# A change to a kernel

A Trainium2 kernel in Tile for eight cores. Each change is traced through the code before it is run; then its result is given, and at the end why.

## The kernel

This version passes the check below.

~~~python
import math
import numpy as np
import concourse.bass as bass
import concourse.tile as tile
from concourse import mybir
F32 = mybir.dt.float32
BF = mybir.dt.bfloat16
I32 = mybir.dt.int32
U32 = mybir.dt.uint32
ALU = mybir.AluOpType
ACT = mybir.ActivationFunctionType
AX = mybir.AxisListType
PSUM = bass.MemoryType.PSUM
N_CORES = 8
B, S, D, H, E, I = 2, 2048, 256, 16, 8, 1024
HD = 16
QN = 512
NB = 4
KT = 16
CH = 3
EPS = 1e-5
LAMBDA_INIT = 0.8 - 0.6 * math.exp(-0.3 * 11)
def input_shard_spec():
    return {"L0_attn_x": ("core_a", None, None)}
def kernel(tc: tile.TileContext, ins: dict, outs: list) -> None:
    nc = tc.nc
    x = ins["L0_attn_x"]
    out = outs[0]
    g = {k.replace("L0_attn_", "").replace("L0_ffn_", ""): v for k, v in ins.items()}
    mask_np = np.zeros((128, 2), np.float32)
    for p in range(128):
        mask_np[p, (p // 16) % 2] = 1.0
    mask_d = nc.inline_tensor(mask_np, name="mask_c")
    sel_np = np.zeros((E, E, 128), np.float32)
    for e in range(E):
        sel_np[e, e, :] = 1.0 / 256.0
    sel_d = nc.inline_tensor(sel_np, name="sel_c")
    iota_d = nc.inline_tensor(np.tile(np.arange(8, dtype=np.float32), (128, 1)), name="iota_c")
    from contextlib import ExitStack
    with ExitStack() as st:
        cp = st.enter_context(tc.tile_pool(name="const", bufs=1))
        wp = st.enter_context(tc.tile_pool(name="work", bufs=2))
        pp = st.enter_context(tc.tile_pool(name="probs", bufs=4))
        psb = st.enter_context(tc.tile_pool(name="psb", bufs=2, space=PSUM))
        psa = st.enter_context(tc.tile_pool(name="psa", bufs=1, space=PSUM))
        psm = st.enter_context(tc.tile_pool(name="psm", bufs=1, space=PSUM))
        def big(nm):
            return psb.tile([128, CH * 512], F32, name=nm, tag="big")
        def misc(shape, dt=F32, nm="misc"):
            return psm.tile(shape, dt, name=nm, tag="misc")
        pid = nc.sync.partition_id()
        xg = []
        for j in range(4):
            t = cp.tile([128, 4, D], BF, name=f"xg{j}")
            off = ((pid + j) % 4) * 512
            nc.sync.dma_start(out=t[:], in_=x[0, bass.ds(off, 512), :].rearrange("(t p) d -> p t d", p=128))
            xg.append(t)
        identf = cp.tile([128, 128], F32, name="identf")
        nc.gpsimd.memset(identf[:], 0.0)
        nc.gpsimd.affine_select(out=identf[:], in_=identf[:], pattern=[[-1, 128]], compare_op=ALU.not_equal, fill=1.0, base=0, channel_multiplier=1)
        ident = cp.tile([128, 128], BF, name="ident")
        nc.vector.tensor_copy(out=ident[:], in_=identf[:])
        V = [cp.tile([128, 4, H, HD + 1], BF, name=f"v{j}") for j in range(4)]
        for j in range(4):
            nc.gpsimd.memset(V[j][:], 1.0)
        ones = cp.tile([128, 128], BF, name="ones")
        nc.gpsimd.memset(ones[:], 1.0)
        nhalf = cp.tile([128, 2], F32, name="nhalf")
        nc.gpsimd.memset(nhalf[:], -0.5)
        econ = cp.tile([128, 1], F32, name="econ")
        nc.gpsimd.memset(econ[:], math.e)
        mask = cp.tile([128, 2], F32, name="mask")
        nc.scalar.dma_start(out=mask[:], in_=mask_d[:, :])
        def load_w(nm, cols, eng):
            t = cp.tile([128, 2, cols], BF, name="w_" + nm)
            eng.dma_start(out=t[:], in_=g[nm][:, :].rearrange("(k p) c -> p k c", p=128))
            return t
        wq = load_w("Wq", 512, nc.scalar)
        wk = load_w("Wk", 512, nc.scalar)
        wv = load_w("Wv", 256, nc.scalar)
        wo = load_w("Wo", 256, nc.gpsimd)
        lam_in = cp.tile([128, 4, HD], BF, name="lam_in")
        for i, nm in enumerate(["lambda_q1", "lambda_k1", "lambda_q2", "lambda_k2"]):
            nc.gpsimd.dma_start(out=lam_in[:, i, :], in_=g[nm][None, :].broadcast_to([128, HD]))
        gam = cp.tile([128, D], BF, name="gam")
        nc.gpsimd.dma_start(out=gam[:], in_=g["gamma"][None, :].broadcast_to([128, D]))
        bet = cp.tile([128, D], BF, name="bet")
        nc.gpsimd.dma_start(out=bet[:], in_=g["beta"][None, :].broadcast_to([128, D]))
        rb = cp.tile([128, E], BF, name="rb")
        nc.gpsimd.dma_start(out=rb[:], in_=g["router_b"][None, :].broadcast_to([128, E]))
        iota = cp.tile([128, 8], F32, name="iota")
        nc.gpsimd.dma_start(out=iota[:], in_=iota_d[:, :])
        prm = cp.tile([32, D], BF, name="prm")
        nc.gpsimd.memset(prm[:], 0.0)
        nc.gpsimd.dma_start(out=prm[0:8, :], in_=g["ln_g"][:, :])
        nc.gpsimd.dma_start(out=prm[8:16, :], in_=g["ln_b"][:, :])
        nc.gpsimd.dma_start(out=prm[16:24, :], in_=g["router_w"][:, :])
        nc.gpsimd.dma_start(out=prm[24:25, :], in_=g["rn_g"][None, :])
        nc.gpsimd.dma_start(out=prm[25:26, :], in_=g["rn_b"][None, :])
        b1 = cp.tile([E, I], BF, name="b1")
        nc.gpsimd.dma_start(out=b1[:], in_=g["b1"][:, :])
        sel = cp.tile([E, E, 128], BF, name="sel")
        nc.gpsimd.dma_start(out=sel[:], in_=sel_d[:, :, :])
        b2 = cp.tile([E, D], BF, name="b2")
        nc.gpsimd.dma_start(out=b2[:], in_=g["b2"][:, :])
        w1 = []
        w2 = []
        for e in range(E):
            t = cp.tile([128, 2, I], BF, name=f"w1_{e}")
            nc.sync.dma_start(out=t[:], in_=g["w1"][e].rearrange("(k p) c -> p k c", p=128))
            w1.append(t)
        for e in range(E):
            t = cp.tile([128, 8, D], BF, name=f"w2_{e}")
            nc.sync.dma_start(out=t[:], in_=g["w2"][e].rearrange("(i p) d -> p i d", p=128))
            w2.append(t)
        xT = [cp.tile([128, 2, 512], BF, name=f"xT{j}") for j in range(4)]
        KTt = [[cp.tile([128, 512], BF, name=f"kt{m}_{j}") for j in range(4)] for m in range(4)]
        QZ = [cp.tile([128, 2, QN], BF, name=f"qz{m}") for m in range(4)]
        def transpose_x(j, split=False):
            ps = misc([128, 2, 512], BF, "xt_ps")
            for t in range(4):
                for k in range(2):
                    nc.tensor.transpose(ps[:, k, t * 128:(t + 1) * 128], xg[j][:, t, k * 128:(k + 1) * 128], ident[:])
            nc.vector.tensor_copy(out=xT[j][:], in_=ps[:])
        def q_mm(ps, m, c0, c1):
            for k in range(2):
                nc.tensor.matmul(ps, lhsT=wq[:, k, m * 128:(m + 1) * 128], rhs=xT[0][:, k, c0:c1], start=(k == 0), stop=(k == 1))
        def q_proj(m, c0, c1, ps):
            q_mm(ps, m, c0, c1)
            for s in range(2):
                nc.vector.tensor_scalar(out=QZ[m][:, s, c0:c1], in0=ps, scalar1=mask[:, s:s + 1], scalar2=None, op0=ALU.mult)
        def k_proj(ps, m, j, eng=None):
            for k in range(2):
                nc.tensor.matmul(ps, lhsT=wk[:, k, m * 128:(m + 1) * 128], rhs=xT[j][:, k, :], start=(k == 0), stop=(k == 1))
            if eng is None:
                nc.vector.tensor_copy(out=KTt[m][j][:], in_=ps)
            else:
                nc.scalar.copy(out=KTt[m][j][:], in_=ps)
        def v_proj(ps, j, h, act=False):
            for t in range(2):
                for k in range(2):
                    nc.tensor.matmul(ps[:, t * 256:(t + 1) * 256], lhsT=xT[j][:, k, (2 * h + t) * 128:(2 * h + t + 1) * 128], rhs=wv[:, k, :],
                                     start=(k == 0 and t == 0), stop=(k == 1), skip_group_check=True)
            dst = V[j][:, 2 * h:2 * h + 2, :, 0:HD]
            src = ps.rearrange("p (t h d) -> p t h d", t=2, h=H)
            if act:
                nc.scalar.copy(out=dst, in_=src)
            else:
                nc.vector.tensor_copy(out=dst, in_=src)
        transpose_x(0)
        q_proj(0, 0, 128, psa.tile([128, 512], F32, name="acc")[:, 0:128])
        k_proj(big("k0_ps")[:, 0:512], 0, 0, eng="act")
        def startup_piece(ci, ps):
            if ci == 0:
                v_proj(ps, 0, 0)
                transpose_x(1)
            elif ci == 1:
                v_proj(ps, 0, 1)
            elif ci == 2:
                k_proj(ps, 0, 1)
                transpose_x(2)
            elif ci == 3:
                v_proj(ps, 1, 0)
            elif ci == 4:
                v_proj(ps, 1, 1)
            elif ci == 5:
                k_proj(ps, 0, 2)
                transpose_x(3)
            elif ci == 6:
                v_proj(ps, 2, 0)
            elif ci == 7:
                v_proj(ps, 2, 1)
            elif ci == 8:
                k_proj(ps, 0, 3)
            elif ci == 9:
                v_proj(ps, 3, 0)
            elif ci == 10:
                v_proj(ps, 3, 1)
            elif ci == 11:
                q_proj(0, 128, 512, ps[:, 0:384])
            elif ci == 12:
                q_proj(1, 0, 512, ps)
        prod = wp.tile([128, 2, HD], F32, name="lprod")
        lsum = wp.tile([128, 2], F32, name="lsum")
        nlam = cp.tile([128, 1], F32, name="nlam")
        lv = lam_in[:].rearrange("p (a b) d -> p a b d", a=2)
        nc.vector.tensor_tensor(out=prod[:], in0=lv[:, :, 0, :], in1=lv[:, :, 1, :], op=ALU.mult)
        nc.vector.tensor_reduce(out=lsum[:], in_=prod[:], axis=AX.X, op=ALU.add)
        nc.scalar.activation(out=lsum[:], in_=lsum[:], func=ACT.Exp)
        nc.vector.tensor_tensor(out=nlam[:], in0=lsum[:, 1:2], in1=lsum[:, 0:1], op=ALU.subtract)
        nc.vector.tensor_scalar(out=nlam[:], in0=nlam[:], scalar1=-LAMBDA_INIT, scalar2=None, op0=ALU.add)
        prmT = cp.tile([128, 2, 32], F32, name="prmT")
        dgb = cp.tile([128, 2, E], F32, name="dgb")
        rwT = cp.tile([128, 2, E], F32, name="rwT")
        rbias = cp.tile([128, E], F32, name="rbias")
        def prep_params():
            ps = misc([128, 2, 32], BF, "prm_ps")
            for k in range(2):
                nc.tensor.transpose(ps[:, k, :], prm[:, k * 128:(k + 1) * 128], ident[0:32, 0:32])
            nc.vector.tensor_copy(out=prmT[:], in_=ps[:])
            nc.vector.tensor_tensor(out=dgb[:], in0=prmT[:, :, 8:16], in1=prmT[:, :, 0:8], op=ALU.subtract)
            nc.vector.tensor_scalar(out=dgb[:], in0=dgb[:], scalar1=1.0 / 256.0, scalar2=None, op0=ALU.mult)
            for k in range(2):
                nc.vector.tensor_scalar(out=rwT[:, k, :], in0=prmT[:, k, 16:24], scalar1=prmT[:, k, 24:25], scalar2=None, op0=ALU.mult)
            ps = misc([128, E], F32, "rb_ps")
            for k in range(2):
                bb = wp.tile([128, 128], F32, name="rnb_b")
                nc.vector.tensor_scalar(out=bb[:], in0=ones[:], scalar1=prmT[:, k, 25:26], scalar2=None, op0=ALU.mult)
                nc.tensor.matmul(ps[:], lhsT=bb[:], rhs=prmT[:, k, 16:24], start=(k == 0), stop=(k == 1))
            nc.vector.tensor_tensor(out=rbias[:], in0=ps[:], in1=rb[:], op=ALU.add)
            for b in range(NB):
                nc.gpsimd.tensor_tensor(out=xb[:, b, :], in0=xg[0][:, b, :], in1=bet[:], op=ALU.add)
        xb = cp.tile([128, NB, D], F32, name="xb")
        def prep_w1(e, h):
            ps = misc([128, 512], F32, "beta_ps")
            for k in range(2):
                bb = wp.tile([128, 128], BF, name="dgb_b")
                nc.vector.tensor_scalar(out=bb[:], in0=ones[:], scalar1=dgb[:, k, e:e + 1], scalar2=None, op0=ALU.mult)
                nc.tensor.matmul(ps[:], lhsT=bb[:], rhs=w1[e][:, k, h * 512:(h + 1) * 512], start=(k == 0), stop=False)
            nc.tensor.matmul(ps[:], lhsT=sel[:, e, :], rhs=b1[:, h * 512:(h + 1) * 512], start=False, stop=True)
            for k in range(2):
                sl = w1[e][:, k, h * 512:(h + 1) * 512]
                nc.vector.scalar_tensor_tensor(out=sl, in0=sl, scalar=prmT[:, k, e:e + 1], in1=ps[:], op0=ALU.mult, op1=ALU.add)
        def rsqrt(v, n):
            y = wp.tile([128, n], F32, name=f"rs_o{n}")
            nc.gpsimd.tensor_tensor(out=y[:], in0=v, in1=nhalf[:, 0:n], op=ALU.pow)
            return y[:]
        def stats(src):
            s6 = wp.tile([128, 6], F32, name="bn6")
            mv = wp.tile([128, 2], F32, name="bn2")
            nc.vector.bn_stats(out=s6[:], in_=src)
            nc.vector.bn_aggr(out=mv[:], in_=s6[:])
            return mv
        asb = [cp.tile([128, D], BF, name=f"asb{b}") for b in range(NB)]
        def finalize(b, m, acc):
            av = acc[:, 0:136].rearrange("p (u c) -> p u c", u=8)
            rec = wp.tile([128, 4, 2], F32, name="rec")
            nc.vector.reciprocal(out=rec[:].rearrange("p a b -> p (a b)"), in_=av[:, :, HD])
            nc.vector.tensor_scalar(out=rec[:, :, 1], in0=rec[:, :, 1], scalar1=nlam[:, 0:1], scalar2=None, op0=ALU.mult)
            tmp = wp.tile([128, 4, 2, HD], F32, name="atmp")
            nc.vector.tensor_tensor(out=tmp[:].rearrange("p a b d -> p (a b) d"), in0=av[:, :, 0:HD],
                                    in1=rec[:].rearrange("p a b -> p (a b)").unsqueeze(2).broadcast_to([128, 8, HD]), op=ALU.mult)
            nc.vector.tensor_tensor(out=asb[b][:, m * 64:(m + 1) * 64].rearrange("p (a d) -> p a d", a=4),
                                    in0=tmp[:, :, 0, :], in1=tmp[:, :, 1, :], op=ALU.add)
        xnT = [cp.tile([128, 2, 128], BF, name=f"xnT{b}") for b in range(NB)]
        comb = [cp.tile([128, E], F32, name=f"comb{b}") for b in range(NB)]
        yac = [cp.tile([128, D], F32, name=f"yac{b}") for b in range(NB)]
        hG = [cp.tile([128, 64, 128], BF, name=f"hG{b}") for b in range(1)]
        yout = [cp.tile([128, D], BF, name=f"yout{b}") for b in range(NB)]
        every = [cp.tile([128, N_CORES, D], BF, name=f"every{b}") for b in range(NB)]
        def post(b):
            ps = misc([128, 2, 128], BF, "at_ps")
            for k in range(2):
                nc.tensor.transpose(ps[:, k, :], asb[b][:, k * 128:(k + 1) * 128], ident[:])
            aT = wp.tile([128, 2, 128], BF, name="aT")
            nc.vector.tensor_copy(out=aT[:], in_=ps[:])
            ps = misc([128, D], F32, "wo_ps")
            for k in range(2):
                nc.tensor.matmul(ps[:], lhsT=aT[:, k, :], rhs=wo[:, k, :], start=(k == 0), stop=(k == 1))
            mv = stats(ps[:])
            ve = wp.tile([128, 1], F32, name="ve")
            nc.vector.tensor_scalar(out=ve[:], in0=mv[:, 1:2], scalar1=EPS, scalar2=None, op0=ALU.add)
            r = rsqrt(ve[:], 1)
            t = wp.tile([128, D], F32, name="ln_t")
            nc.vector.scalar_tensor_tensor(out=t[:], in0=ps[:], scalar=mv[:, 0:1], in1=gam[:], op0=ALU.subtract, op1=ALU.mult)
            y = wp.tile([128, D], F32, name="ln_y")
            nc.vector.scalar_tensor_tensor(out=y[:], in0=t[:], scalar=r, in1=xb[:, b, :], op0=ALU.mult, op1=ALU.add)
            mv = stats(y[:])
            vv = wp.tile([128, 2], F32, name="vv")
            nc.vector.tensor_scalar(out=vv[:, 0:1], in0=mv[:, 1:2], scalar1=1.0 + EPS, scalar2=EPS * EPS, op0=ALU.mult, op1=ALU.add)
            nc.vector.tensor_scalar(out=vv[:, 1:2], in0=mv[:, 1:2], scalar1=EPS, scalar2=None, op0=ALU.add)
            r = rsqrt(vv[:], 2)
            xn = wp.tile([128, D], F32, name="xn")
            nc.vector.tensor_scalar(out=xn[:], in0=y[:], scalar1=mv[:, 0:1], scalar2=r[:, 0:1], op0=ALU.subtract, op1=ALU.mult)
            hid = wp.tile([128, D], F32, name="hid")
            nc.gpsimd.tensor_scalar(out=hid[:], in0=y[:], scalar1=mv[:, 0:1], scalar2=r[:, 1:2], op0=ALU.subtract, op1=ALU.mult)
            ps = misc([128, 2, 128], F32, "xn_ps")
            for k in range(2):
                nc.tensor.transpose(ps[:, k, :], xn[:, k * 128:(k + 1) * 128], identf[:])
            nc.vector.tensor_scalar(out=xnT[b][:], in0=ps[:], scalar1=1.0, scalar2=None, op0=ALU.add)
            xnf = wp.tile([128, 2, 128], F32, name="xnf")
            nc.vector.tensor_copy(out=xnf[:], in_=ps[:])
            ps = misc([128, E], F32, "lg_ps")
            for k in range(2):
                nc.tensor.matmul(ps[:], lhsT=xnf[:, k, :], rhs=rwT[:, k, :], start=(k == 0), stop=(k == 1))
            lg = wp.tile([128, E], F32, name="lg")
            nc.vector.tensor_tensor(out=lg[:], in0=ps[:], in1=rbias[:], op=ALU.add)
            mx = wp.tile([128, 8], F32, name="mx")
            nc.vector.max(out=mx[:], in_=lg[:])
            ix = wp.tile([128, 8], U32, name="ix")
            nc.vector.max_index(out=ix[:], in_max=mx[:], in_values=lg[:])
            ixf = wp.tile([128, 8], F32, name="ixf")
            nc.vector.tensor_copy(out=ixf[:], in_=ix[:])
            ww = wp.tile([128, 2], F32, name="ww")
            nc.vector.tensor_tensor(out=ww[:, 1:2], in0=mx[:, 1:2], in1=mx[:, 0:1], op=ALU.subtract)
            nc.gpsimd.tensor_tensor(out=ww[:, 1:2], in0=econ[:], in1=ww[:, 1:2], op=ALU.pow)
            nc.vector.tensor_scalar(out=ww[:, 0:1], in0=ww[:, 1:2], scalar1=1.0, scalar2=None, op0=ALU.add)
            nc.vector.reciprocal(out=ww[:, 0:1], in_=ww[:, 0:1])
            nc.vector.tensor_tensor(out=ww[:, 1:2], in0=ww[:, 1:2], in1=ww[:, 0:1], op=ALU.mult)
            c2 = wp.tile([128, 8], F32, name="c2")
            nc.vector.tensor_scalar(out=comb[b][:], in0=iota[:], scalar1=ixf[:, 0:1], scalar2=ww[:, 0:1], op0=ALU.is_equal, op1=ALU.mult)
            nc.vector.tensor_scalar(out=c2[:], in0=iota[:], scalar1=ixf[:, 1:2], scalar2=ww[:, 1:2], op0=ALU.is_equal, op1=ALU.mult)
            nc.vector.tensor_tensor(out=comb[b][:], in0=comb[b][:], in1=c2[:], op=ALU.add)
            cb = wp.tile([128, E], BF, name="cb")
            nc.vector.tensor_copy(out=cb[:], in_=comb[b][:])
            ps = misc([E, 128], BF, "ct_ps")
            nc.tensor.transpose(ps[:], cb[:], ident[:])
            cT = wp.tile([E, 128], BF, name="cT")
            nc.vector.tensor_copy(out=cT[:], in_=ps[:])
            ps = misc([128, D], F32, "b2_ps")
            nc.tensor.matmul(ps[:], lhsT=cT[:], rhs=b2[:], start=True, stop=True)
            nc.vector.tensor_tensor(out=yac[b][:], in0=ps[:], in1=hid[:], op=ALU.add)
        def ffn1_chunk(b, c0):
            G = hG[0]
            c1 = min(64, c0 + 4 * CH)
            ps = big("g1_ps")
            for c in range(c0, c1):
                e, i = divmod(c, 8)
                for k in range(2):
                    nc.tensor.matmul(ps[:, (c - c0) * 128:(c - c0 + 1) * 128], lhsT=w1[e][:, k, i * 128:(i + 1) * 128],
                                     rhs=xnT[b][:, k, :], start=(k == 0 and (c - c0) % 4 == 0), stop=(k == 1), skip_group_check=True)
            nc.scalar.activation(out=G[:, c0:c1, :].rearrange("p c t -> p (c t)"), in_=ps[:, 0:(c1 - c0) * 128], func=ACT.Gelu)
            return c1
        def ffn1(b):
            c = 0
            while c < 64:
                c = ffn1_chunk(b, c)
        g2ps = {}
        def ffn2(b, e, half, alt=False):
            G = hG[0]
            if half == 0:
                g2ps[b, e] = psa.tile([128, 512], F32, name="acc")[:, 0:D] if alt else misc([128, D], F32, "g2_ps")[:]
            ps = g2ps[b, e]
            for i in range(4 * half, 4 * half + 4):
                nc.tensor.matmul(ps, lhsT=G[:, e * 8 + i, :], rhs=w2[e][:, i, :], start=(i == 0), stop=(i == 7))
            if half == 1:
                nc.vector.scalar_tensor_tensor(out=yac[b][:], in0=ps, scalar=comb[b][:, e:e + 1], in1=yac[b][:], op0=ALU.mult, op1=ALU.add)
        from concourse.kernels.custom_comms.mesh import tile_mesh_allgather_device
        of = out[:, :, :].rearrange("n s d -> (n s) d").rearrange("(r b p) d -> p r b d", p=128, b=NB)
        def final(b):
            mv = stats(yac[b][:])
            ve = wp.tile([128, 1], F32, name="ve2")
            nc.vector.tensor_scalar(out=ve[:], in0=mv[:, 1:2], scalar1=EPS, scalar2=None, op0=ALU.add)
            r = rsqrt(ve[:], 1)
            nc.vector.tensor_scalar(out=yout[b][:], in0=yac[b][:], scalar1=mv[:, 0:1], scalar2=r, op0=ALU.subtract, op1=ALU.mult)
            tile_mesh_allgather_device(tc, every[b][:], yout[b][:], "R p f -> S p R f", replica_groups=[list(range(N_CORES))])
            nc.sync.dma_start(out=of[:, :, b, :], in_=every[b][:])
        banks = [(b, m, kp, hh) for b in range(NB) for m in range(4) for kp in range(KT // 2) for hh in range(4)]
        NST = 32
        chunks = [banks[i:i + 2] for i in range(0, NST, 2)] + [banks[i:i + CH] for i in range(NST, len(banks), CH)]
        accs = {}
        def qk(ci):
            ps = big("s_ps")
            for r in range(2):
                for j, (b, m, kp, hh) in enumerate(chunks[ci]):
                    kt = 2 * kp + r
                    rows = slice(32 * hh, 32 * hh + 32)
                    nc.tensor.matmul(ps[:, j * 512 + r * 256:j * 512 + r * 256 + 256],
                                     lhsT=KTt[m][kt // 4][rows, (kt % 4) * 128:(kt % 4 + 1) * 128],
                                     rhs=QZ[m][rows, :, b * 128:(b + 1) * 128], start=(r == 0), stop=True, skip_group_check=True)
            if ci * 2 < NST:
                startup_piece(ci, ps[:, 1024:1536])
            return ps
        def exp(ci, ps):
            n = len(chunks[ci]) * 512
            p = pp.tile([128, CH * 512], BF, name="p_sb")
            nc.scalar.activation(out=p[:, 0:n], in_=ps[:, 0:n], func=ACT.Exp, scale=0.25)
            return p
        def av(ci, p):
            for j, (b, m, kp, hh) in enumerate(chunks[ci]):
                if (b, m) not in accs:
                    accs[(b, m)] = psa.tile([128, 512], F32, name="acc")
                acc = accs[(b, m)]
                h = m * 4 + hh
                for r in range(2):
                    kt = 2 * kp + r
                    for s in range(2):
                        u = 2 * hh + s
                        o = j * 512 + r * 256 + s * 128
                        nc.tensor.matmul(acc[:, u * 17:(u + 1) * 17], lhsT=p[:, o:o + 128],
                                         rhs=V[kt // 4][:, kt % 4, h, :], start=(kt == 0 and u == 0), stop=(kt == KT - 1), skip_group_check=True)
                if kp == KT // 2 - 1 and hh == 3:
                    finalize(b, m, acc)
        work = {}
        def at(ci, fn, *a):
            work.setdefault(ci, []).append((fn, a))
        def k_late(m, j):
            k_proj(misc([128, 512], F32, "k_ps")[:], m, j)
        def q_late(m):
            q_proj(m, 0, 512, misc([128, 512], F32, "q_ps")[:])
        n0 = NST // 2
        gl = 32.0 / CH
        for j in range(4):
            at(9 + j, k_late, 1, j)
        for m in range(2, 4):
            base = n0 + int((m - 2) * gl)
            at(base + 1, q_late, m)
            for j in range(4):
                at(base + 2 + 2 * j, k_late, m, j)
        at(n0 + 10, prep_params)
        for e in range(E):
            for h in range(2):
                at(n0 + 18 + (e * 2 + h) * 3 // 2, prep_w1, e, h)
        for b in range(NB - 1):
            base = n0 + int(((b + 1) * 4 - 1) * gl) + 3
            at(base, post, b)
            at(base + 12, ffn1, b)
            for e in range(E):
                at(base + 14 + 2 * e, ffn2, b, e, 0)
                at(base + 15 + 2 * e, ffn2, b, e, 1)
            at(base + 16 + 2 * E, final, b)
        n = len(chunks)
        pend = []
        s_ps = qk(0)
        for ci in range(n):
            p = exp(ci, s_ps)
            if ci + 1 < n:
                s_ps = qk(ci + 1)
            pend.append((ci, p))
            if len(pend) > 1:
                av(*pend.pop(0))
            for fn, a in work.get(ci, []):
                fn(*a)
        for pr in pend:
            av(*pr)
        b = NB - 1
        post(b)
        c, done = 0, 0
        while c < 64:
            c = ffn1_chunk(b, c)
            while done < (c - 12) // 8 or (c == 64 and done < E):
                ffn2(b, done, 0, alt=done % 2 == 1)
                ffn2(b, done, 1)
                done += 1
        final(b)
~~~

## The check

Each version is built for the chip and then run in the instruction-level simulator with its race detector on. The run must end, and the outputs must be finite and agree with the reference within bounds. A version can fail by a data race, a semaphore race, a deadlock, NaN or inf, wrong values, a read of memory that it has not written, or a refusal by the build. The simulator fills memory that was never written with NaN and refuses most reads of bytes that still belong to an earlier tile. Tile gives a tile its slot at its first write; tiles of one tag take their slots in the order in which the code first writes them, while other ready work may be reordered; a deadlock over slots is found when the kernel is built.

## Change 1, to the kernel above

~~~diff
--- before.py
+++ after.py
@@ -35,6 +35,10 @@
     for e in range(E):
         sel_np[e, e, :] = 1.0 / 256.0
     sel_d = nc.inline_tensor(sel_np, name="sel_c")
+    ind_np = np.zeros((128, 8), np.float32)
+    for p in range(128):
+        ind_np[p, p // 16] = 1.0
+    ind_d = nc.inline_tensor(ind_np, name="ind_c")
     iota_d = nc.inline_tensor(np.tile(np.arange(8, dtype=np.float32), (128, 1)), name="iota_c")
     from contextlib import ExitStack
     with ExitStack() as st:
@@ -44,6 +48,9 @@
         psb = st.enter_context(tc.tile_pool(name="psb", bufs=2, space=PSUM))
         psa = st.enter_context(tc.tile_pool(name="psa", bufs=1, space=PSUM))
         psm = st.enter_context(tc.tile_pool(name="psm", bufs=1, space=PSUM))
+        early = ExitStack()
+        ep = early.enter_context(tc.tile_pool(name="early", bufs=1))
+        ew = early.enter_context(tc.tile_pool(name="earlyw", bufs=2))
         def big(nm):
             return psb.tile([128, CH * 512], F32, name=nm, tag="big")
         def misc(shape, dt=F32, nm="misc"):
@@ -51,7 +58,7 @@
         pid = nc.sync.partition_id()
         xg = []
         for j in range(4):
-            t = cp.tile([128, 4, D], BF, name=f"xg{j}")
+            t = ep.tile([128, 4, D], BF, name=f"xg{j}")
             off = ((pid + j) % 4) * 512
             nc.sync.dma_start(out=t[:], in_=x[0, bass.ds(off, 512), :].rearrange("(t p) d -> p t d", p=128))
             xg.append(t)
@@ -62,7 +69,7 @@
         nc.vector.tensor_copy(out=ident[:], in_=identf[:])
         V = [cp.tile([128, 4, H, HD + 1], BF, name=f"v{j}") for j in range(4)]
         for j in range(4):
-            nc.gpsimd.memset(V[j][:], 1.0)
+            nc.gpsimd.memset(V[j][:, :, :, HD:HD + 1], 1.0)
         ones = cp.tile([128, 128], BF, name="ones")
         nc.gpsimd.memset(ones[:], 1.0)
         nhalf = cp.tile([128, 2], F32, name="nhalf")
@@ -71,38 +78,40 @@
         nc.gpsimd.memset(econ[:], math.e)
         mask = cp.tile([128, 2], F32, name="mask")
         nc.scalar.dma_start(out=mask[:], in_=mask_d[:, :])
-        def load_w(nm, cols, eng):
-            t = cp.tile([128, 2, cols], BF, name="w_" + nm)
+        def load_w(nm, cols, eng, pool):
+            t = pool.tile([128, 2, cols], BF, name="w_" + nm)
             eng.dma_start(out=t[:], in_=g[nm][:, :].rearrange("(k p) c -> p k c", p=128))
             return t
-        wq = load_w("Wq", 512, nc.scalar)
-        wk = load_w("Wk", 512, nc.scalar)
-        wv = load_w("Wv", 256, nc.scalar)
-        wo = load_w("Wo", 256, nc.gpsimd)
+        wk = load_w("Wk", 512, nc.scalar, ep)
+        wq = load_w("Wq", 512, nc.scalar, ep)
+        wv = load_w("Wv", 256, nc.scalar, ep)
         lam_in = cp.tile([128, 4, HD], BF, name="lam_in")
         for i, nm in enumerate(["lambda_q1", "lambda_k1", "lambda_q2", "lambda_k2"]):
-            nc.gpsimd.dma_start(out=lam_in[:, i, :], in_=g[nm][None, :].broadcast_to([128, HD]))
-        gam = cp.tile([128, D], BF, name="gam")
-        nc.gpsimd.dma_start(out=gam[:], in_=g["gamma"][None, :].broadcast_to([128, D]))
+            nc.sync.dma_start(out=lam_in[:, i, :], in_=g[nm][None, :].broadcast_to([128, HD]))
+        ind = cp.tile([128, 8], BF, name="ind")
+        nc.gpsimd.dma_start(out=ind[:], in_=ind_d[:, :])
         bet = cp.tile([128, D], BF, name="bet")
-        nc.gpsimd.dma_start(out=bet[:], in_=g["beta"][None, :].broadcast_to([128, D]))
-        rb = cp.tile([128, E], BF, name="rb")
-        nc.gpsimd.dma_start(out=rb[:], in_=g["router_b"][None, :].broadcast_to([128, E]))
-        iota = cp.tile([128, 8], F32, name="iota")
-        nc.gpsimd.dma_start(out=iota[:], in_=iota_d[:, :])
+        nc.sync.dma_start(out=bet[:], in_=g["beta"][None, :].broadcast_to([128, D]))
         prm = cp.tile([32, D], BF, name="prm")
         nc.gpsimd.memset(prm[:], 0.0)
-        nc.gpsimd.dma_start(out=prm[0:8, :], in_=g["ln_g"][:, :])
-        nc.gpsimd.dma_start(out=prm[8:16, :], in_=g["ln_b"][:, :])
-        nc.gpsimd.dma_start(out=prm[16:24, :], in_=g["router_w"][:, :])
-        nc.gpsimd.dma_start(out=prm[24:25, :], in_=g["rn_g"][None, :])
-        nc.gpsimd.dma_start(out=prm[25:26, :], in_=g["rn_b"][None, :])
+        nc.sync.dma_start(out=prm[0:8, :], in_=g["ln_g"][:, :])
+        nc.sync.dma_start(out=prm[8:16, :], in_=g["ln_b"][:, :])
+        nc.sync.dma_start(out=prm[16:24, :], in_=g["router_w"][:, :])
+        nc.sync.dma_start(out=prm[24:25, :], in_=g["rn_g"][None, :])
+        nc.sync.dma_start(out=prm[25:26, :], in_=g["rn_b"][None, :])
+        gam = cp.tile([128, D], BF, name="gam")
+        nc.sync.dma_start(out=gam[:], in_=g["gamma"][None, :].broadcast_to([128, D]))
+        rb = cp.tile([128, E], BF, name="rb")
+        nc.sync.dma_start(out=rb[:], in_=g["router_b"][None, :].broadcast_to([128, E]))
+        wo = load_w("Wo", 256, nc.sync, cp)
+        iota = cp.tile([128, 8], F32, name="iota")
+        nc.sync.dma_start(out=iota[:], in_=iota_d[:, :])
         b1 = cp.tile([E, I], BF, name="b1")
-        nc.gpsimd.dma_start(out=b1[:], in_=g["b1"][:, :])
+        nc.sync.dma_start(out=b1[:], in_=g["b1"][:, :])
         sel = cp.tile([E, E, 128], BF, name="sel")
         nc.gpsimd.dma_start(out=sel[:], in_=sel_d[:, :, :])
         b2 = cp.tile([E, D], BF, name="b2")
-        nc.gpsimd.dma_start(out=b2[:], in_=g["b2"][:, :])
+        nc.sync.dma_start(out=b2[:], in_=g["b2"][:, :])
         w1 = []
         w2 = []
         for e in range(E):
@@ -113,7 +122,8 @@
             t = cp.tile([128, 8, D], BF, name=f"w2_{e}")
             nc.sync.dma_start(out=t[:], in_=g["w2"][e].rearrange("(i p) d -> p i d", p=128))
             w2.append(t)
-        xT = [cp.tile([128, 2, 512], BF, name=f"xT{j}") for j in range(4)]
+        xT = [ep.tile([128, 2, 512], BF, name=f"xT{j}") for j in range(4)]
+        xb = cp.tile([128, NB, D], F32, name="xb")
         KTt = [[cp.tile([128, 512], BF, name=f"kt{m}_{j}") for j in range(4)] for m in range(4)]
         QZ = [cp.tile([128, 2, QN], BF, name=f"qz{m}") for m in range(4)]
         def transpose_x(j, split=False):
@@ -147,9 +157,11 @@
                 nc.scalar.copy(out=dst, in_=src)
             else:
                 nc.vector.tensor_copy(out=dst, in_=src)
+        ET = mybir.EngineType
+        st.enter_context(tc.manual_schedule(engines={ET.PE, ET.Activation, ET.DVE}))
         transpose_x(0)
+        k_proj(big("k0_ps")[:, 0:512], 0, 0, eng="act")
         q_proj(0, 0, 128, psa.tile([128, 512], F32, name="acc")[:, 0:128])
-        k_proj(big("k0_ps")[:, 0:512], 0, 0, eng="act")
         def startup_piece(ci, ps):
             if ci == 0:
                 v_proj(ps, 0, 0)
@@ -180,15 +192,16 @@
                 q_proj(0, 128, 512, ps[:, 0:384])
             elif ci == 12:
                 q_proj(1, 0, 512, ps)
-        prod = wp.tile([128, 2, HD], F32, name="lprod")
-        lsum = wp.tile([128, 2], F32, name="lsum")
         nlam = cp.tile([128, 1], F32, name="nlam")
-        lv = lam_in[:].rearrange("p (a b) d -> p a b d", a=2)
-        nc.vector.tensor_tensor(out=prod[:], in0=lv[:, :, 0, :], in1=lv[:, :, 1, :], op=ALU.mult)
-        nc.vector.tensor_reduce(out=lsum[:], in_=prod[:], axis=AX.X, op=ALU.add)
-        nc.scalar.activation(out=lsum[:], in_=lsum[:], func=ACT.Exp)
-        nc.vector.tensor_tensor(out=nlam[:], in0=lsum[:, 1:2], in1=lsum[:, 0:1], op=ALU.subtract)
-        nc.vector.tensor_scalar(out=nlam[:], in0=nlam[:], scalar1=-LAMBDA_INIT, scalar2=None, op0=ALU.add)
+        def lam_fn():
+            prod = wp.tile([128, 2, HD], F32, name="lprod")
+            lsum = wp.tile([128, 2], F32, name="lsum")
+            lv = lam_in[:].rearrange("p (a b) d -> p a b d", a=2)
+            nc.vector.tensor_tensor(out=prod[:], in0=lv[:, :, 0, :], in1=lv[:, :, 1, :], op=ALU.mult)
+            nc.vector.tensor_reduce(out=lsum[:], in_=prod[:], axis=AX.X, op=ALU.add)
+            nc.scalar.activation(out=lsum[:], in_=lsum[:], func=ACT.Exp)
+            nc.vector.tensor_tensor(out=nlam[:], in0=lsum[:, 1:2], in1=lsum[:, 0:1], op=ALU.subtract)
+            nc.vector.tensor_scalar(out=nlam[:], in0=nlam[:], scalar1=-LAMBDA_INIT, scalar2=None, op0=ALU.add)
         prmT = cp.tile([128, 2, 32], F32, name="prmT")
         dgb = cp.tile([128, 2, E], F32, name="dgb")
         rwT = cp.tile([128, 2, E], F32, name="rwT")
@@ -210,7 +223,6 @@
             nc.vector.tensor_tensor(out=rbias[:], in0=ps[:], in1=rb[:], op=ALU.add)
             for b in range(NB):
                 nc.gpsimd.tensor_tensor(out=xb[:, b, :], in0=xg[0][:, b, :], in1=bet[:], op=ALU.add)
-        xb = cp.tile([128, NB, D], F32, name="xb")
         def prep_w1(e, h):
             ps = misc([128, 512], F32, "beta_ps")
             for k in range(2):
@@ -242,18 +254,95 @@
                                     in1=rec[:].rearrange("p a b -> p (a b)").unsqueeze(2).broadcast_to([128, 8, HD]), op=ALU.mult)
             nc.vector.tensor_tensor(out=asb[b][:, m * 64:(m + 1) * 64].rearrange("p (a d) -> p a d", a=4),
                                     in0=tmp[:, :, 0, :], in1=tmp[:, :, 1, :], op=ALU.add)
-        xnT = [cp.tile([128, 2, 128], BF, name=f"xnT{b}") for b in range(NB)]
+        GROUPS = [(0, 1), (2,), (3,)]
+        GOF = {0: (0, 0), 1: (0, 1), 2: (1, 0), 3: (2, 0)}
+        xnT = [cp.tile([128, 2, 128 * len(gr)], BF, name=f"xnT{i}") for i, gr in enumerate(GROUPS)]
         comb = [cp.tile([128, E], F32, name=f"comb{b}") for b in range(NB)]
         yac = [cp.tile([128, D], F32, name=f"yac{b}") for b in range(NB)]
-        hG = [cp.tile([128, 64, 128], BF, name=f"hG{b}") for b in range(1)]
         yout = [cp.tile([128, D], BF, name=f"yout{b}") for b in range(NB)]
-        every = [cp.tile([128, N_CORES, D], BF, name=f"every{b}") for b in range(NB)]
-        def post(b):
+        aslow = [cp.tile([128, D], BF, name=f"aslow{b}") for b in range(NB)]
+        for b in range(NB):
+            nc.gpsimd.memset(aslow[b][:], 0.0)
+        red = cp.tile([8, 4, 8], F32, name="red")
+        flag = cp.tile([128, 1], I32, name="flag")
+        LIM = (4.0 * 60.0) ** 2
+        def g_sq(m, j):
+            ps = misc([8, 512], F32, "sq_ps")
+            if j < 4:
+                sq = ew.tile([128, 512], BF, name="ksq")
+                nc.gpsimd.tensor_tensor(out=sq[:], in0=KTt[m][j][:], in1=KTt[m][j][:], op=ALU.mult)
+                nc.tensor.matmul(ps[:], lhsT=ind[:], rhs=sq[:], start=True, stop=True)
+            else:
+                for s in range(2):
+                    sq = ew.tile([128, 512], BF, name="ksq")
+                    nc.gpsimd.tensor_tensor(out=sq[:], in0=QZ[m][:, s, :], in1=QZ[m][:, s, :], op=ALU.mult)
+                    nc.tensor.matmul(ps[:], lhsT=ind[:], rhs=sq[:], start=(s == 0), stop=(s == 1))
+            nc.vector.tensor_reduce(out=red[:, m, j:j + 1], in_=ps[:], axis=AX.X, op=ALU.max)
+        def g_flag():
+            bd = wp.tile([8, 4], F32, name="g_bd")
+            nc.vector.tensor_reduce(out=bd[:], in_=red[:, :, 0:4], axis=AX.X, op=ALU.max)
+            nc.vector.tensor_tensor(out=bd[:], in0=bd[:], in1=red[:, :, 4], op=ALU.mult)
+            nc.vector.tensor_scalar(out=bd[:], in0=bd[:], scalar1=LIM, scalar2=None, op0=ALU.is_le)
+            ok = wp.tile([8, 1], F32, name="g_ok")
+            nc.vector.tensor_reduce(out=ok[:], in_=bd[:], axis=AX.X, op=ALU.min)
+            nc.vector.tensor_scalar(out=ok[:], in0=ok[:], scalar1=-1.0, scalar2=1.0, op0=ALU.mult, op1=ALU.add)
+            un = wp.tile([8, 128], BF, name="g_un")
+            nc.vector.tensor_scalar(out=un[:], in0=ones[0:8, :], scalar1=ok[:, 0:1], scalar2=None, op0=ALU.mult)
+            ps = misc([128, 1], F32, "fl_ps")
+            nc.tensor.matmul(ps[:], lhsT=un[:], rhs=ones[0:8, 0:1], start=True, stop=True)
+            nc.vector.tensor_copy(out=flag[:], in_=ps[:])
+        def slow_head(ps, pt, b, m, hh, s, t0):
+            rows = slice(32 * hh, 32 * hh + 32)
+            h = m * 4 + hh
+            qs = QZ[m][rows, s, b * 128:(b + 1) * 128]
+            mx = wp.tile([128, 4], F32, name="sl_mx")
+            for j in range(4):
+                nc.tensor.matmul(ps[:, 0:512], lhsT=qs, rhs=KTt[m][j][rows, :], start=True, stop=True)
+                nc.vector.tensor_reduce(out=mx[:, j:j + 1], in_=ps[:, 0:512], axis=AX.X, op=ALU.max)
+            nm = wp.tile([128, 1], F32, name="sl_nm")
+            nc.vector.tensor_reduce(out=nm[:], in_=mx[:], axis=AX.X, op=ALU.max)
+            nc.vector.tensor_scalar(out=nm[:], in0=nm[:], scalar1=-0.25, scalar2=None, op0=ALU.mult)
+            o = ps[:, 1024:1024 + HD + 1]
+            for j in range(4):
+                nc.tensor.matmul(ps[:, 0:512], lhsT=qs, rhs=KTt[m][j][rows, :], start=True, stop=True)
+                p = wp.tile([128, 512], BF, name="sl_p")
+                nc.scalar.activation(out=p[:], in_=ps[:, 0:512], func=ACT.Exp, scale=0.25, bias=nm[:, 0:1])
+                for t in range(4):
+                    nc.tensor.transpose(pt[:, t * 128:(t + 1) * 128], p[:, t * 128:(t + 1) * 128], ident[:])
+                pT = wp.tile([128, 512], BF, name="sl_pT")
+                nc.vector.tensor_copy(out=pT[:], in_=pt[:])
+                for t in range(4):
+                    nc.tensor.matmul(o, lhsT=pT[:, t * 128:(t + 1) * 128], rhs=V[j][:, t, h, :], start=(j == 0 and t == 0), stop=(j == 3 and t == 3))
+            r = wp.tile([128, 1], F32, name="sl_r")
+            nc.vector.reciprocal(out=r[:], in_=ps[:, 1024 + HD:1024 + HD + 1])
+            if s == 0:
+                nc.vector.tensor_scalar(out=t0[:], in0=ps[:, 1024:1024 + HD], scalar1=r[:, 0:1], scalar2=None, op0=ALU.mult)
+            else:
+                nc.vector.tensor_scalar(out=r[:], in0=r[:], scalar1=nlam[:, 0:1], scalar2=None, op0=ALU.mult)
+                nc.vector.scalar_tensor_tensor(out=aslow[b][:, h * HD:(h + 1) * HD], in0=ps[:, 1024:1024 + HD], scalar=r[:, 0:1], in1=t0[:],
+                                               op0=ALU.mult, op1=ALU.add)
+        def g_if():
+            fv = nc.values_load(flag[0:1, 0:1], engines=[ET.PE, ET.Activation, ET.DVE])
+            ps = big("sl_ps")
+            pt = misc([128, 512], BF, "sl_pt")
+            with tc.If(fv > 0):
+                for b in range(NB):
+                    for m in range(4):
+                        for hh in range(4):
+                            t0 = wp.tile([128, HD], F32, name="sl_t0")
+                            for s in range(2):
+                                slow_head(ps, pt, b, m, hh, s, t0)
+        T = {}
+        def p0(b):
+            nc.vector.copy_predicated(out=asb[b][:], mask=flag[:].broadcast_to([128, D]), data=aslow[b][:])
             ps = misc([128, 2, 128], BF, "at_ps")
             for k in range(2):
                 nc.tensor.transpose(ps[:, k, :], asb[b][:, k * 128:(k + 1) * 128], ident[:])
             aT = wp.tile([128, 2, 128], BF, name="aT")
             nc.vector.tensor_copy(out=aT[:], in_=ps[:])
+            T[b] = [aT]
+        def p1(b):
+            aT, = T[b]
             ps = misc([128, D], F32, "wo_ps")
             for k in range(2):
                 nc.tensor.matmul(ps[:], lhsT=aT[:, k, :], rhs=wo[:, k, :], start=(k == 0), stop=(k == 1))
@@ -274,12 +363,19 @@
             nc.vector.tensor_scalar(out=xn[:], in0=y[:], scalar1=mv[:, 0:1], scalar2=r[:, 0:1], op0=ALU.subtract, op1=ALU.mult)
             hid = wp.tile([128, D], F32, name="hid")
             nc.gpsimd.tensor_scalar(out=hid[:], in0=y[:], scalar1=mv[:, 0:1], scalar2=r[:, 1:2], op0=ALU.subtract, op1=ALU.mult)
+            T[b] = [xn, hid]
+        def p2(b):
+            xn, hid = T[b]
+            gi, go = GOF[b]
             ps = misc([128, 2, 128], F32, "xn_ps")
             for k in range(2):
                 nc.tensor.transpose(ps[:, k, :], xn[:, k * 128:(k + 1) * 128], identf[:])
-            nc.vector.tensor_scalar(out=xnT[b][:], in0=ps[:], scalar1=1.0, scalar2=None, op0=ALU.add)
+            nc.vector.tensor_scalar(out=xnT[gi][:, :, go * 128:(go + 1) * 128], in0=ps[:], scalar1=1.0, scalar2=None, op0=ALU.add)
             xnf = wp.tile([128, 2, 128], F32, name="xnf")
             nc.vector.tensor_copy(out=xnf[:], in_=ps[:])
+            T[b] = [xnf, hid]
+        def p3(b):
+            xnf, hid = T[b]
             ps = misc([128, E], F32, "lg_ps")
             for k in range(2):
                 nc.tensor.matmul(ps[:], lhsT=xnf[:, k, :], rhs=rwT[:, k, :], start=(k == 0), stop=(k == 1))
@@ -287,13 +383,16 @@
             nc.vector.tensor_tensor(out=lg[:], in0=ps[:], in1=rbias[:], op=ALU.add)
             mx = wp.tile([128, 8], F32, name="mx")
             nc.vector.max(out=mx[:], in_=lg[:])
+            ww = wp.tile([128, 2], F32, name="ww")
+            nc.vector.tensor_tensor(out=ww[:, 1:2], in0=mx[:, 1:2], in1=mx[:, 0:1], op=ALU.subtract)
+            nc.gpsimd.tensor_tensor(out=ww[:, 1:2], in0=econ[:], in1=ww[:, 1:2], op=ALU.pow)
             ix = wp.tile([128, 8], U32, name="ix")
             nc.vector.max_index(out=ix[:], in_max=mx[:], in_values=lg[:])
             ixf = wp.tile([128, 8], F32, name="ixf")
             nc.vector.tensor_copy(out=ixf[:], in_=ix[:])
-            ww = wp.tile([128, 2], F32, name="ww")
-            nc.vector.tensor_tensor(out=ww[:, 1:2], in0=mx[:, 1:2], in1=mx[:, 0:1], op=ALU.subtract)
-            nc.gpsimd.tensor_tensor(out=ww[:, 1:2], in0=econ[:], in1=ww[:, 1:2], op=ALU.pow)
+            T[b] = [hid, ww, ixf]
+        def p4(b):
+            hid, ww, ixf = T[b]
             nc.vector.tensor_scalar(out=ww[:, 0:1], in0=ww[:, 1:2], scalar1=1.0, scalar2=None, op0=ALU.add)
             nc.vector.reciprocal(out=ww[:, 0:1], in_=ww[:, 0:1])
             nc.vector.tensor_tensor(out=ww[:, 1:2], in0=ww[:, 1:2], in1=ww[:, 0:1], op=ALU.mult)
@@ -303,36 +402,56 @@
             nc.vector.tensor_tensor(out=comb[b][:], in0=comb[b][:], in1=c2[:], op=ALU.add)
             cb = wp.tile([128, E], BF, name="cb")
             nc.vector.tensor_copy(out=cb[:], in_=comb[b][:])
+            T[b] = [hid, cb]
+        def p5(b):
+            hid, cb = T[b]
             ps = misc([E, 128], BF, "ct_ps")
             nc.tensor.transpose(ps[:], cb[:], ident[:])
             cT = wp.tile([E, 128], BF, name="cT")
             nc.vector.tensor_copy(out=cT[:], in_=ps[:])
+            T[b] = [hid, cT]
+        def p6(b):
+            hid, cT = T[b]
             ps = misc([128, D], F32, "b2_ps")
             nc.tensor.matmul(ps[:], lhsT=cT[:], rhs=b2[:], start=True, stop=True)
             nc.vector.tensor_tensor(out=yac[b][:], in0=ps[:], in1=hid[:], op=ALU.add)
-        def ffn1_chunk(b, c0):
-            G = hG[0]
-            c1 = min(64, c0 + 4 * CH)
+        POST = [(p0, 0), (p1, 1), (p2, 5), (p3, 6), (p4, 8), (p5, 9), (p6, 10)]
+        hg = {}
+        def g1(gi, c0):
+            w = 128 * len(GROUPS[gi])
+            per = CH * 512 // w
+            pb = 512 // w
+            c1 = min(64, c0 + per)
+            if gi == 0 and c0 == 0:
+                early.close()
+                hg["pool"] = st.enter_context(tc.tile_pool(name="hgp", bufs=1))
+                hg[0] = hg["pool"].tile([128, 64, 256], BF, name="hG", tag="hG")
+            if gi == 1 and c0 == 0:
+                hg[1] = hg[2] = hg["pool"].tile([128, 64, 256], BF, name="hG2", tag="hG")
+            G = hg[gi][:, :, 0:256] if gi == 0 else hg[gi][:].rearrange("p c (u t) -> p (c u) t", u=2)[:, (gi - 1) * 64:gi * 64, :]
             ps = big("g1_ps")
             for c in range(c0, c1):
                 e, i = divmod(c, 8)
                 for k in range(2):
-                    nc.tensor.matmul(ps[:, (c - c0) * 128:(c - c0 + 1) * 128], lhsT=w1[e][:, k, i * 128:(i + 1) * 128],
-                                     rhs=xnT[b][:, k, :], start=(k == 0 and (c - c0) % 4 == 0), stop=(k == 1), skip_group_check=True)
-            nc.scalar.activation(out=G[:, c0:c1, :].rearrange("p c t -> p (c t)"), in_=ps[:, 0:(c1 - c0) * 128], func=ACT.Gelu)
+                    nc.tensor.matmul(ps[:, (c - c0) * w:(c - c0 + 1) * w], lhsT=w1[e][:, k, i * 128:(i + 1) * 128],
+                                     rhs=xnT[gi][:, k, :], start=(k == 0 and (c - c0) % pb == 0), stop=(k == 1), skip_group_check=True)
+            nc.scalar.activation(out=G[:, c0:c1, :].rearrange("p c t -> p (c t)"), in_=ps[:, 0:(c1 - c0) * w], func=ACT.Gelu)
             return c1
-        def ffn1(b):
+        def g1_all(gi):
             c = 0
             while c < 64:
-                c = ffn1_chunk(b, c)
+                c = g1(gi, c)
         g2ps = {}
-        def ffn2(b, e, half, alt=False):
-            G = hG[0]
+        def g2(b, e, half, alt=False):
+            gi, go = GOF[b]
+            G = hg[gi]
             if half == 0:
                 g2ps[b, e] = psa.tile([128, 512], F32, name="acc")[:, 0:D] if alt else misc([128, D], F32, "g2_ps")[:]
             ps = g2ps[b, e]
             for i in range(4 * half, 4 * half + 4):
-                nc.tensor.matmul(ps, lhsT=G[:, e * 8 + i, :], rhs=w2[e][:, i, :], start=(i == 0), stop=(i == 7))
+                c = e * 8 + i
+                lh = G[:, c, go * 128:(go + 1) * 128] if gi == 0 else G[:].rearrange("p c (u t) -> p (c u) t", u=2)[:, (gi - 1) * 64 + c, :]
+                nc.tensor.matmul(ps, lhsT=lh, rhs=w2[e][:, i, :], start=(i == 0), stop=(i == 7))
             if half == 1:
                 nc.vector.scalar_tensor_tensor(out=yac[b][:], in0=ps, scalar=comb[b][:, e:e + 1], in1=yac[b][:], op0=ALU.mult, op1=ALU.add)
         from concourse.kernels.custom_comms.mesh import tile_mesh_allgather_device
@@ -343,8 +462,9 @@
             nc.vector.tensor_scalar(out=ve[:], in0=mv[:, 1:2], scalar1=EPS, scalar2=None, op0=ALU.add)
             r = rsqrt(ve[:], 1)
             nc.vector.tensor_scalar(out=yout[b][:], in0=yac[b][:], scalar1=mv[:, 0:1], scalar2=r, op0=ALU.subtract, op1=ALU.mult)
-            tile_mesh_allgather_device(tc, every[b][:], yout[b][:], "R p f -> S p R f", replica_groups=[list(range(N_CORES))])
-            nc.sync.dma_start(out=of[:, :, b, :], in_=every[b][:])
+            ev = wp.tile([128, N_CORES, D], BF, name="every")
+            tile_mesh_allgather_device(tc, ev[:], yout[b][:], "R p f -> S p R f", replica_groups=[list(range(N_CORES))])
+            nc.sync.dma_start(out=of[:, :, b, :], in_=ev[:])
         banks = [(b, m, kp, hh) for b in range(NB) for m in range(4) for kp in range(KT // 2) for hh in range(4)]
         NST = 32
         chunks = [banks[i:i + 2] for i in range(0, NST, 2)] + [banks[i:i + CH] for i in range(NST, len(banks), CH)]
@@ -389,26 +509,33 @@
         def q_late(m):
             q_proj(m, 0, 512, misc([128, 512], F32, "q_ps")[:])
         n0 = NST // 2
-        gl = 32.0 / CH
+        at(12, lam_fn)
         for j in range(4):
             at(9 + j, k_late, 1, j)
         for m in range(2, 4):
-            base = n0 + int((m - 2) * gl)
+            base = n0 + int((m - 2) * 32 / CH)
             at(base + 1, q_late, m)
             for j in range(4):
                 at(base + 2 + 2 * j, k_late, m, j)
-        at(n0 + 10, prep_params)
+        for i in range(20):
+            at(14 + (i * 7) // 5, g_sq, i // 5, i % 5)
+        at(43, g_flag)
+        at(45, g_if)
+        at(26, prep_params)
         for e in range(E):
             for h in range(2):
-                at(n0 + 18 + (e * 2 + h) * 3 // 2, prep_w1, e, h)
+                at(46 + (e * 2 + h) * 2, prep_w1, e, h)
+        def fin_ci(b):
+            return n0 + -(-((b + 1) * 128 - NST) // CH) + 1
         for b in range(NB - 1):
-            base = n0 + int(((b + 1) * 4 - 1) * gl) + 3
-            at(base, post, b)
-            at(base + 12, ffn1, b)
-            for e in range(E):
-                at(base + 14 + 2 * e, ffn2, b, e, 0)
-                at(base + 15 + 2 * e, ffn2, b, e, 1)
-            at(base + 16 + 2 * E, final, b)
+            for fn, d in POST:
+                at(fin_ci(b) + d, fn, b)
+        at(fin_ci(1) + 7, g1_all, 0)
+        for e in range(E):
+            for h in range(4):
+                at(fin_ci(1) + 11 + e * 4 + h, g2, h // 2, e, h % 2)
+        at(fin_ci(1) + 12 + 32, final, 0)
+        at(fin_ci(1) + 14 + 32, final, 1)
         n = len(chunks)
         pend = []
         s_ps = qk(0)
@@ -419,17 +546,47 @@
             pend.append((ci, p))
             if len(pend) > 1:
                 av(*pend.pop(0))
-            for fn, a in work.get(ci, []):
+            for fn, a in work.pop(ci, []):
                 fn(*a)
+        L = NB - 1
+        c = g1(1, 0)
         for pr in pend:
             av(*pr)
-        b = NB - 1
-        post(b)
-        c, done = 0, 0
+        for ci in sorted(work):
+            for fn, a in work[ci]:
+                fn(*a)
+        c = g1(1, c)
+        p0(L)
+        c = g1(1, c)
+        p1(L)
         while c < 64:
-            c = ffn1_chunk(b, c)
-            while done < (c - 12) // 8 or (c == 64 and done < E):
-                ffn2(b, done, 0, alt=done % 2 == 1)
-                ffn2(b, done, 1)
-                done += 1
-        final(b)
+            c = g1(1, c)
+        g2(2, 0, 0, alt=True)
+        g2(2, 0, 1)
+        g2(2, 1, 0)
+        g2(2, 1, 1)
+        p2(L)
+        c = g1(2, 0)
+        p3(L)
+        p4(L)
+        c = g1(2, c)
+        g2(2, 2, 0, alt=True)
+        g2(2, 2, 1)
+        p5(L)
+        g2(2, 3, 0, alt=True)
+        g2(2, 3, 1)
+        p6(L)
+        jobs = [(2, e) for e in range(4, E)] + [(L, e) for e in range(E)]
+        i = 0
+        while jobs or c < 64:
+            if c < 64:
+                c = g1(2, c)
+            for _ in range(2):
+                if jobs and (jobs[0][0] == 2 or jobs[0][1] * 8 + 8 <= c - 12 or c == 64):
+                    b, e = jobs.pop(0)
+                    g2(b, e, 0, alt=i % 2 == 1)
+                    g2(b, e, 1)
+                    i += 1
+                    if (b, e) == (2, E - 1):
+                        final(2)
+        final(L)
~~~

### Trace

1. The diff, in order.
- `ind_np`/`ind_d`: a new [128,8] group indicator.
- New SBUF pools `early` (bufs=1) and `earlyw` (bufs=2), entered on their own ExitStack. `xg`, `wq`, `wk`, `wv` and `xT` move into `early`.
- The V memset shrinks to column HD. Most parameter DMAs move to `nc.sync`. `xb` is declared earlier.
- `manual_schedule` covers PE, Activation and DVE. k_proj now precedes q_proj.
- Lambda work becomes `lam_fn`. xnT is grouped, `hG` is replaced by pool `hgp`, and `aslow`, `red` and `flag` are new.
- `g_sq`, `g_flag`, `slow_head` and `g_if` are new. `post` is split into p0..p6.
- `g1`/`g2` replace ffn1/ffn2. `every` moves to `wp` with two buffers. The `at(...)` schedule and the tail are rewritten.

2. V memset. Do bytes 0:HD of V stay unwritten? `dst = V[j][:, 2*h:2*h+2, :, 0:HD]` writes them. Pieces 0,1 fill V[0]; 3,4 V[1]; 6,7 V[2]; 9,10 V[3]. av(0) is issued at ci=1, after qk(0) and qk(1). av(4) reads kt 4,5 after piece 3, and av(12) reads kt 12 after piece 9. All columns have a writer first.

3. DMAs moved to sync. HWDGE cannot cast. `sel_d` and `ind_d` (F32 to BF) stay on gpsimd, and iota and mask are F32 to F32. The other sources are kernel inputs. x, Wq, w1 and w2 already went to BF over sync or scalar without a cast. The dtypes of gamma, ln_g and the rest are not printed, so a small doubt remains.

4. Projections under program order. KTt[0][1] comes from piece 2 and is first read in qk(4); KTt[0][2] from piece 5, read in qk(8); KTt[0][3] from piece 8, read in qk(12). For m=1, k_late runs at 9..12 and q in piece 12, and the first read is qk(16), issued at ci=15. For m=2, bank 64 lies in chunk 26; q_late runs at 17 and k_late at 18,20,22,24, while qk(26) is issued at 25. For m=3, bank 96 is in chunk 37 and its last k_late is at 34. nlam is made at ci=12, and its first reader finalize(0,0) comes in av(15) at ci=16. Every write precedes its read.

5. g_sq. i=0..19 lands at 14,15,16,18,19,21,...,40. i=15..19 (m=3) lands at 35,36,37,39,40, after 34. The output [8,512] F32 fills one bank. `red[:, m, j:j+1]` is written for all m<4, j<5, and g_flag at 43 reads exactly 0:4 and 4. Columns 5..7 are never read. gpsimd touches only SBUF here, and the reductions read one PSUM operand each.

6. PSUM tags. psb has 2x3 banks, psa 1 and psm 1, 8 in all. Can `big("sl_ps")` at ci=45 starve? s_ps(46) holds one slot; s_ps(45) is freed by exp(45), already earlier in ACT order. sl_ps is released before qk(47) needs a slot. g1_all(0) at ci=99 works the same way, its chunks passing one after another through the free slot.

7. misc has one buffer. Does a g2 half 0 hold it across another misc user? That would hang PE, which now issues in program order. fin_ci(0)=16+32+1=49, fin_ci(1)=16+75+1=92, fin_ci(2)=16+118+1=135. Post stages run at 49..59, 92..102 and 135..145. g2 occupies 103..134: half 0 at 103+4e, half 1 at 104+4e, then b=1 at 105+4e and 106+4e. prep_w1 ends at 46+30=76, and prep_params, g_sq and g_if are all earlier. p0(2) at 135 misses the last g2 by one step. Each b,e pair is adjacent, with nothing between its halves that allocates misc. In the tail every half 0 is followed directly by its half 1. No cycle.

8. Slow path. `flag` is I32 copied from PSUM; values_load and `tc.If(fv > 0)` name the same three engines, and the body uses PE, DVE and ACT only. When it is not taken, sl_ps and sl_pt are unread afterwards. aslow is memset to 0.0 for all b before p0's copy_predicated, so no NaN can arrive. Its two SBUF tensor inputs start at partition 0. LIM corresponds to a scaled logit of 60, so ordinary data gives flag 0 and asb is unchanged. If taken, scores use bank 0 of sl_ps and `o` uses bank 2, so the start flags do not clear each other. Whether copy_predicated accepts an I32 mask with BF data is not stated by the Trainium skill.

9. early.close() at ci=99. Are early tiles read later? xg[0] is last read by prep_params at 26, xT by k_late at 34, and ksq by g_sq at 40. All are traced before hgp is entered. early and earlyw are the last SBUF pools entered, so the close is stack-like.

10. Space. const comes to about 124,448 bytes, including w1+w2 at 65,536, KTt at 16,384 and V at 8,704. work: about 14,432 x 2 = 28,864, of which `every` is 8,192. probs is 12,288. That makes 165,600. Adding hG at 32,768 gives 198,368; adding early (about 23 KiB) gives 189,152. The SBUF page of the Trainium skill leaves about 208 KiB. It fits by 14 KiB.

11. g1/g2 indices. gi=0: w=256, per=6, pb=2. Two outputs share each bank, start only on the first; the second finds clear bits and overwrites, as the skill's PSUM page describes for disjoint columns. The last trip is 60..64. gi=1,2: w=128, per=12, pb=4, last 60..64. hG2 viewed as (c u) is 128 blocks; gi=1 uses 0..63 and gi=2 uses 64..127, and g2 applies the same view. hG2's first write waits for g2 of b=0,1, all issued by 134, before g1(1,0) in the tail.

12. xnT[0] is filled by p2(0) at 54 and p2(1) at 97, before g1_all at 99. yac[1] is made by p6(1) at 102, and g2 for b=1 starts at 105. xnT[1] is written at 140. In the tail, p2(L) precedes g1(2,0), p6(L) precedes any g2(3,·), and the jobs condition `jobs[0][1]*8+8 <= c-12` keeps reads behind writes.

13. wp tiles across stages: aT, xn, hid, xnf, ww, ixf, cb, cT. Only one b is in its stages at a time. final(0) at 136 uses bn2 and rs_o1, each consumed inside its own function. Two buffers suffice.

14. `ev` reuse: b=2 takes b=0's slot, whose last reader is the `of` DMA. Peers write this tile remotely. The helper's ready signal decides whether they wait, and its lines are not printed. The local slot release does wait for that DMA, and the tile passed is the helper's output, so no fault shows in the printed lines.

15. Weighing: no printed line gives a certain fault. The riskiest new access is the single misc buffer under in-order PE issue. It is closed by `at(fin_ci(1) + 11 + e * 4 + h, g2, ...)`, ending at 134 before p0(2) at 135. Residual risk lies in the `every` reuse, in tc.If under manual order, and in copy_predicated's dtypes. A pass is forecast.

Verdict before the run: it passes the check (chance of passing: 75 in 100).

### Result

The version passed the check.

## Why change 1 passed

A near version deadlocked:

~~~text
concourse.bass_interp.DeadlockException: Deadlock detected!
Tile ct_ps_11859 (needed by I-11860, InstMatmult from kernel.py::409) is waiting for a slot of tag 'misc' of pool 'psm' (bufs=1); all of that tag's slots are held by g2_ps_11833.
If the tiles on a line above must be live at the same time, raise bufs= for their tag or give some of them another tag.
Core 0, ins I-11862, InstTensorCopy from kernel.py::411 deadlocked waiting for instruction I-11860, InstMatmult from kernel.py::409 to complete in instruction I-11862
Core 0, ins I-11863, InstMatmult from kernel.py::454 deadlocked waiting for instruction I-11860, InstMatmult from kernel.py::409 to start in instruction I-11863
[cut]
~~~

From that version to this one:

~~~diff
--- before.py
+++ after.py
@@ -534,5 +534,5 @@
         for e in range(E):
             for h in range(4):
-                at(fin_ci(1) + 8 + e * 4 + h, g2, h // 2, e, h % 2)
+                at(fin_ci(1) + 11 + e * 4 + h, g2, h // 2, e, h % 2)
         at(fin_ci(1) + 12 + 32, final, 0)
         at(fin_ci(1) + 14 + 32, final, 1)
~~~

The easiest place to break is the one-buffer tag `misc` of pool `psm`. `g2` takes its tile at `if half == 0` and gives it up only after half 1, which runs at a later `ci`. PE keeps program order under `manual_schedule`, so any other `misc` tile first written between the two halves waits for ever.

`fin_ci(1)` is 16 + 75 + 1 = 92. `POST` puts p4, p5 and p6 of b=1 at 100, 101 and 102. With `fin_ci(1) + 8`, half 0 for b=0, e=0 runs at 100. At 101, p5(1), registered first, writes `ct_ps` ahead of half 1.

That is the message: `ct_ps_11859` waits for a slot of `misc` held by `g2_ps_11833`. The matmul I-11863, likely the first of half 1, waits for I-11860 to start.

With `fin_ci(1) + 11` the first half 0 is at 103, after p6(1) at 102, and the last half 1 is at 134, before p0(2) at 135. `h // 2` and `h % 2` keep the halves of a pair adjacent. The slot-and-order rule comes from the message and the printed code. Tile found the cycle while building, so the near version gave no program for a chip.

The trace in hindsight. The forecast was right. Step 7 decided it: post stages at 92..102, `g2` at 103..134, p0(2) at 135, and no `misc` tile between halves. Recounted, these hold, and the near version shows that the window has a start as well as the end that step 15 names. By the printed order of registration the start has one trip to spare: with `fin_ci(1) + 10`, p6(1) at 102 would still come before half 0 at 102. The end has none: with `fin_ci(1) + 12`, p0(2) at 135 would come between the last half 0 at 134 and its half 1 at 135. The space sum of step 10 also recounts to 165,600 and 198,368 bytes.

Step 3 (input dtypes), step 8 (I32 mask with BF data, flag 0 on ordinary data) and step 14 (the gather helper's handshake) rested on lines not printed or on a guess. The pass settles the build's acceptance of the mask and the DMAs, and that the simulator reported no race on `every`. Whether the slow branch was ever taken is not shown.

To carry over. When a PSUM tile of a one-buffer tag stays live across separately scheduled work items on an in-order engine, list every other user of that tag by trip number, and check both ends of the window, including the order of items within one trip.
